# A change to a kernel

A Trainium2 kernel in Tile. Each change is traced through the code before it is run; then its result is given, and at the end why.

## The inputs

The reference program's inputs, by name, type and shape:

~~~text
x: float32 [4, 32, 128, 128]
L0_conv_norm1_w: float32 [1]
L0_conv_norm1_b: float32 [1]
L0_conv_Kcw: float32 [1, 32, 32, 17, 2]
L0_conv_Ksw: float32 [32, 1]
L0_conv_Qcw: float32 [1, 32, 32, 17, 2]
L0_conv_Qsw: float32 [32, 1]
L0_conv_Vcw: float32 [1, 32, 32, 17, 2]
L0_conv_Vsw: float32 [32, 1]
L0_conv_Pcw: float32 [32, 1, 64, 33, 2]
L0_conv_Psw: float32 [1, 32]
L0_conv_attn_w: float32 [1]
L0_conv_attn_b: float32 [1]
L0_conv_norm2_w: float32 [1]
L0_conv_norm2_b: float32 [1]
L0_conv_m0cw: float32 [1, 1, 64, 33, 2]
L0_conv_m0sw: float32 [1, 1]
L0_conv_m1cw: float32 [1, 1, 64, 33, 2]
L0_conv_m1sw: float32 [1, 1]
L0_conv_mon_w: float32 [1]
L0_conv_mon_b: float32 [1]
L1_attn_W1: float32 [256, 16]
L1_attn_b1: float32 [16]
L1_attn_w2: float32 [16, 1]
L1_attn_b2: float32 [1]
L1_ffn_router_w: float32 [128, 8]
L1_ffn_router_b: float32 [8]
L1_ffn_expert_w: float32 [8, 128, 128]
L1_ffn_expert_b: float32 [8, 128]
~~~

## The kernel

This version passes the check below. Parts that the changes do not touch are left out, as marked.

~~~python
import numpy as np
import concourse.bass as bass
import concourse.tile as tile
from concourse import mybir
from concourse.masks import make_identity
F32 = mybir.dt.float32
AF = mybir.ActivationFunctionType
ALU = mybir.AluOpType
AX = mybir.AxisListType
PSUM = bass.MemoryType.PSUM
P = 128
B, T, H, C = 4, 32, 128, 128
NH = 32
KX, KY = 64, 33
KA = 17
GI = 8
NPIX = H * C
A = 16
GROUP_SIZES = (6, 5, 5)
DSCALE = 128.0
NE = 8
IC = 1024
NB = IC // P
QC = 512
QB = QC // P
(N1W, N1B, AW, AB, N2W, N2B, MW, MB, S0, S1, B2) = range(11)
B1, W2, RB = 11, 27, 43
NSMALL = 51
# ... lines 29 to 59 left out
NX = 1 + 3 * KY
NCONST = 192 + 128 + 2 * NX + 32 + 4 + 96 + 64 + P + 32
NM = KX * KY
NK = 13
def _signs():
    groups = []
    a = 0
    for m in GROUP_SIZES:
        s = np.zeros((A + 1, 2**m), np.float32)
        for n in range(2**m):
            for i in range(m):
                s[a + i, n] = -1.0 if n >> i & 1 else 1.0
        groups.append(s)
        a += m
    groups[0][A] = 1.0
    return np.concatenate(groups, 1)
def _inv_std(nc, small, out, var, eps, nhalf):
    n = out.shape[1]
    ve = small.tile([P, n], F32, name="ve", tag=f"ve{n}")
    nc.vector.tensor_scalar(ve, var, eps, None, ALU.add)
    nc.gpsimd.tensor_tensor(out, ve, nhalf.to_broadcast([P, n]), ALU.pow)
def layer0(
    tc, x, kcw, qcw, vcw, pcw, m0cw, m1cw, mcol0, heads, small_row, by_p, inv_cols, dram, x1
):
    nc = tc.nc
    pools = [tc.tile_pool(name="l0_const", bufs=1), tc.tile_pool(name="l0_ps", bufs=2, space=PSUM)]
    pools.append(tc.tile_pool(name="l0_x", bufs=2))
    const, ps, images = (p.__enter__() for p in pools)
    def load(b):
        xt = images.tile([P, T, C], F32, name=f"x_{b}", tag="x")
        for g in range(0, T, GI):
            eng = nc.sync if g % 16 == 0 else nc.scalar
            eng.dma_start(out=xt[:, g : g + GI], in_=x[b, g : g + GI].rearrange("t w c -> w t c"))
        return xt
    loaded = load(0)
    cst = const.tile([P, NCONST], F32, name="cst")
    nc.sync.dma_start(out=cst, in_=by_p)
    icol = const.tile([2 * KY, P], F32, name="icol")
    nc.sync.dma_start(out=icol, in_=inv_cols)
    at = [0]
    def columns(n):
        at[0] += n
        return cst[:, at[0] - n : at[0]]
# ... lines 103 to 107 left out
    par = const.tile([P, NSMALL], F32, name="par")
    nc.sync.dma_start(out=par, in_=small_row.partition_broadcast(P))
    ident = const.tile([P, P], F32, name="ident")
    make_identity(nc, ident)
    mean_w = const.tile([P, P], F32, name="mean_w")
    nc.vector.memset(mean_w, 0.5 / P)
    one_of_8 = const.tile([P, 39], F32, name="one_of_8")
    nc.vector.memset(one_of_8, 0.0)
    nc.vector.memset(one_of_8[:, 7:8], 1.0)
    ones = const.tile([P, P], F32, name="ones")
    nc.vector.memset(ones, 1.0)
    mcw, energy, cross = [], [], []
    for n, src in enumerate((m0cw, m1cw)):
        t = const.tile([P, KY, 2], F32, name=f"mcw{n}_raw")
        m = const.tile([P, 2], F32, name=f"mcol{n}")
# ... lines 123 to 126 left out
        w = const.tile([P, 2, KY], F32, name=f"mcw{n}")
        nc.vector.tensor_copy(w, t.rearrange("p y r -> p r y"))
        mcw.append(w)
        sq = const.tile([P, 2, KY], F32, name=f"msq{n}")
        nc.vector.tensor_mul(sq, w, w)
        en = const.tile([P, KY], F32, name=f"energy{n}")
        nc.vector.tensor_tensor(en, sq[:, 0], sq[:, 1], ALU.add)
        lone = const.tile([P, 1], F32, name=f"lone{n}")
        nc.vector.tensor_scalar(lone, en[:, 0:1], 0.5, None, ALU.mult)
        nc.vector.tensor_scalar(en, en, 2.0, None, ALU.mult)
        h = const.tile([P, 2], F32, name=f"hermitian{n}")
# ... lines 138 to 140 left out
        cr = const.tile([P, KY], F32, name=f"cross{n}")
# ... lines 142 to 151 left out
    w_re = const.tile([P, KA, NH], F32, name="w_re")
    w_im = const.tile([P, KA, NH], F32, name="w_im")
    qk = const.tile([NH, NH], F32, name="qk")
    gb = const.tile([P, 2, 2, NM], F32, name="gb")
    hs = const.tile([NH, 4], F32, name="hs")
    nc.scalar.dma_start(out=hs, in_=heads)
    ks, qs, vs, psw = (hs[:, i : i + 1] for i in range(4))
    pv = const.tile([2 * NH, 1], F32, name="pv")
    nc.scalar.dma_start(out=pv[:NH], in_=heads[:, 2:3])
    nc.scalar.dma_start(out=pv[NH:], in_=heads[:, 2:3])
    psw2 = const.tile([2 * NH, 1], F32, name="psw2")
# ... lines 163 to 165 left out
    with tc.tile_pool(name="l0_prep", bufs=1) as prep:
        def padded(src, name):
            raw = prep.tile([NH, 32, KA, 2], F32, name=f"{name}_raw")
            nc.sync.dma_start(out=raw, in_=src)
            out = []
            for ri in range(2):
                t = prep.tile([NH, KX, KA], F32, name=f"{name}_{ri}")
# ... lines 173 to 175 left out
                c0 = prep.tile([NH, KX], F32, name=f"{name}_c0_{ri}")
# ... lines 177 to 189 left out
        t1 = prep.tile([NH, KX, KA], F32, name="t1")
        t2 = prep.tile([NH, KX, KA], F32, name="t2")
        wd = prep.tile([NH, KA, 2, KX], F32, name="wd")
# ... lines 193 to 197 left out
        ):
# ... lines 199 to 206 left out
            for y0 in range(0, KA, 16):
                n = min(16, KA - y0)
                pt = ps.tile([P, 16, NH], F32, name="pt", tag="a")
# ... lines 210 to 217 left out
        qk1 = prep.tile([NH, 1], F32, name="qk1")
        nc.vector.tensor_scalar(qk1, qs, ks, 128.0, ALU.mult, ALU.mult)
        qkd = prep.tile([NH, NH], F32, name="qkd")
        nc.vector.tensor_scalar(qkd, ident[:NH, :NH], qk1, None, ALU.mult)
        ones_n = prep.tile([NH, NH], F32, name="ones_n")
        nc.vector.memset(ones_n, 1.0)
        pq = ps.tile([NH, NH], F32, name="pq", tag="a")
        nc.tensor.matmul(pq, ones_n, qkd, start=True, stop=True)
        nc.vector.tensor_copy(qk, pq)
        pw = prep.tile([NH, KX, KY, 2], F32, name="pw")
        nc.sync.dma_start(out=pw, in_=pcw)
        p1 = prep.tile([NH, KX, KA], F32, name="p1")
        nc.vector.tensor_scalar(p1, pw[:, :, :KA, 0], psw, None, ALU.add)
        gd = dram.tile([2, NH, NM], F32, name="gd")
        for ri, (b, d, op) in enumerate(
            ((v_re, v_im, ALU.subtract), (v_im, v_re, ALU.add))
        ):
            g = prep.tile([NH, KX, KY], F32, name=f"g{ri}")
# ... lines 236 to 247 left out
    work = [
        tc.tile_pool(name="l0_big", bufs=1),
        tc.tile_pool(name="l0_grp", bufs=2),
        tc.tile_pool(name="l0_small", bufs=1),
# ... lines 252 to 255 left out
    def evacuate(out, in_):
        flip[0] ^= 1
        if flip[0]:
            nc.scalar.copy(out, in_)
        else:
            nc.vector.tensor_copy(out, in_)
    def per_image(name):
        return small.tile([P, T], F32, name=name, tag=name)
    def scalars(op, name, a, b):
        out = per_image(name)
        if isinstance(b, float) or b.shape[1] == 1:
            nc.vector.tensor_scalar(out, a, b, None, op)
        else:
            nc.vector.tensor_tensor(out, a, b, op)
        return out
    def inv_std(name, var, n=T):
        ve, r, t = (one(f"{name}{k}", n) for k in ("_ve", "", "_t"))
        nc.vector.tensor_scalar(ve, var, 1e-5, None, ALU.add)
        nc.scalar.activation(r, ve, AF.Ln)
        nc.scalar.activation(r, r, AF.Exp, scale=-0.5)
        nc.vector.tensor_mul(t, r, r)
        nc.vector.tensor_mul(t, t, ve)
        nc.vector.tensor_scalar(t, t, -0.5, 1.5, ALU.mult, ALU.add)
        nc.vector.tensor_mul(r, r, t)
        return r, ve
    def stats(name, st):
        pk = small.tile([P, 2, T], F32, name="pk", tag="pk")
        sq = small.tile([P, T, 2], F32, name="pk_sq", tag="pk_sq")
        nc.vector.tensor_tensor(pk[:, 0], st[:, :, 1], st[:, :, 4], ALU.add)
        nc.vector.tensor_tensor(pk[:, 1], st[:, :, 2], st[:, :, 5], ALU.add)
        nc.vector.tensor_mul(sq, st[:, :, 1::3], st[:, :, 1::3])
        nc.vector.scalar_tensor_tensor(
            pk[:, 1], pk[:, 1], 1.0 / 64, sq[:, :, 0], ALU.mult, ALU.add
        )
        nc.vector.tensor_tensor(pk[:, 1], pk[:, 1], sq[:, :, 1], ALU.add)
        m = ps.tile([P, 2, T], F32, name="m", tag="wide")
        nc.tensor.matmul(m, mean_w, pk, start=True, stop=True)
        mean, var = per_image(f"{name}_mean"), per_image(f"{name}_var")
        nc.vector.tensor_copy(mean, m[:, 0])
        nc.vector.tensor_mul(var, mean, mean)
        nc.vector.tensor_tensor(var, m[:, 1], var, ALU.subtract)
        return mean, var
    def forward(images, c1, c2, take, change=None):
        n = c1.shape[1]
        z = grp.tile([P, GI, 192], F32, name="z", tag="z")
        for k in range(0, GI, 2):
            pz = ps.tile([P, 2, 192], F32, name="pz", tag="a")
# ... lines 303 to 307 left out
        for k in range(0, GI, 4):
            px = ps.tile([P, 4, n], F32, name="px", tag="b")
# ... lines 310 to 313 left out
    def inverse(spec, take):
        for k in range(0, GI, 4):
            pv2 = ps.tile([2 * KY, 4, P], F32, name="pv2", tag="a")
            for j in range(4):
                nc.tensor.matmul(pv2[:, j], spec[:, k + j], inv, start=True, stop=True)
            v = grp.tile([2 * KY, 4, P], F32, name="v", tag="v", bufs=3)
            evacuate(v, pv2)
            four = ps.tile([P, 4, C], F32, name="four", tag="b")
            for j in range(4):
                nc.tensor.matmul(four[:, j], v[:, j], icol, start=True, stop=True)
            take(k, four)
    def logarithms():
        tc.keep_in_program_order(nc.scalar.preload_act_table_set("natural_log_exp_and_others"))
    logarithms()
    GROUPS = range(0, T, GI)
    def sums(name, matrix, src):
        m = ps.tile(list(src.shape), F32, name=name, tag="wide")
        nc.tensor.matmul(m, matrix, src, start=True, stop=True)
        return m
    def one(name, n=1):
        return small.tile([P, n], F32, name=name, tag=name)
    def image_sums(b, xt):
        rows8 = ps.tile([64, 4, C], F32, name="rows8", tag="wide")
        for g in GROUPS:
            xx2 = grp.tile([P, GI, C], F32, name="xx2", tag="pr", bufs=6)
# ... lines 339 to 349 left out
        ev = grp.tile([64, 4, C], F32, name="ev", tag="v", bufs=3)
        nc.scalar.copy(ev, rows8)
        s12 = ps.tile([P, 2, 512], F32, name="s12", tag="wide")[:, :, :T]
# ... lines 353 to 356 left out
        sv = small.tile([P, 2, T], F32, name="sv", tag="sv")
# ... lines 358 to 366 left out
        gr, _ = inv_std("gn_r", gv, 1)
        gs = one("gs")
        nc.vector.tensor_mul(gs, gm, gr)
        both = small.tile([P, 2, 32], F32, name="both", tag="both")
        nc.vector.tensor_scalar(both[:, 0], of_group, gr, None, ALU.mult)
        nc.vector.tensor_scalar(both[:, 1], of_group, gs, -1.0, ALU.mult, ALU.mult)
        by_group = small.tile([P, 2, 32], F32, name="by_group", tag="by_group")
        nc.vector.tensor_copy(by_group, sums("bg", ones, both))
        n = 1 + 2 * KY
        colg = small.tile([P, 2, n], F32, name="colg", tag="colg")
# ... lines 377 to 388 left out
        y12 = small.tile([P, 2, T], F32, name="y12", tag="y12")
# ... lines 390 to 400 left out
        yr, _ = inv_std("n1_r", yv)
# ... lines 402 to 404 left out
    for b in range(B):
        xt = loaded
# ... lines 407 to 410 left out
        xx = big.tile([P, T, n], F32, name=f"xx_{b}", tag="xx")
        for g in GROUPS:
            def scaled(k, px):
                i = slice(g + k, g + k + 4)
                nc.vector.tensor_tensor(
                    xx[:, i], px, ysc[:, i].unsqueeze(2).to_broadcast([P, 4, n]), ALU.mult
                )
            def less_mean(z):
                nc.vector.tensor_scalar(z[:, :, 0], z[:, :, 0], m128, None, ALU.subtract)
                nc.vector.tensor_scalar(z[:, :, P], z[:, :, P], m128, None, ALU.add)
            forward([xt[:, g + t] for t in range(GI)], colg[:, 0], colg[:, 1], scaled, less_mean)
        def xi_of(yy):
            return xx[:, :, 1 + yy]
        def xf_of(yy):
            return xx[:, :, 1 + KY + yy]
# ... lines 426 to 431 left out
        xd = dram.tile([T, 2, KX, KY], F32, name=f"xd_{b}")
# ... lines 433 to 437 left out
        xm = big.tile([P, 2 * KA, T], F32, name=f"xm_{b}", tag="rs")
        xp = ps.tile([P, KA, T], F32, name="xp", tag="wide")
# ... lines 440 to 446 left out
        so = ps.tile([T, T], F32, name="so", tag="wide")
# ... lines 448 to 452 left out
        sod = grp.tile([T, T, T], F32, name="sod", tag="pr", bufs=6)
# ... lines 454 to 459 left out
        sp = ps.tile([P, T, 16], F32, name="sp", tag="b")
        for yy in range(KA):
            xs_p = xp[:, yy].unsqueeze(2).to_broadcast(tt)
            xs_s = xm[:, yy].unsqueeze(2).to_broadcast(tt)
            pa = grp.tile(tt, F32, name="pa", tag="pr", bufs=6)
            pb = grp.tile(tt, F32, name="pb", tag="pr", bufs=6)
# ... lines 466 to 481 left out
        spt = grp.tile([P, T, 16], F32, name="spt", tag="v", bufs=3)
        nc.scalar.copy(spt, sp)
        nn = [2 * NH, T, 16]
        sc = ps.tile(nn, F32, name="sc", tag="wide")
# ... lines 486 to 500 left out
        ph = grp.tile(nn, F32, name="ph", tag="pr", bufs=6)
        mx = small.tile([2 * NH, 16], F32, name="mx", tag="mx")
# ... lines 503 to 505 left out
        sm = small.tile([2 * NH, 16], F32, name="sm", tag="mx")
# ... lines 507 to 509 left out
        prd = dram.tile([2, T, 16, T], F32, name=f"prd_{b}")
        pr = big.tile([P, 4, 2, T], F32, name=f"pr_{b}", tag="prob")
# ... lines 512 to 525 left out
        for h in range(2):
            r = slice(32 * h, 32 * h + 32)
            cm = ps.tile([P, T, 16], F32, name="cm", tag="a")
            nc.tensor.matmul(cm, pv[r].to_broadcast([NH, P]), ph[r], start=True, stop=True)
            cd = grp.tile([P, T, 16], F32, name="cd", tag="v", bufs=3)
# ... lines 531 to 535 left out
        bd = small.tile([P, 4, T], F32, name="bd", tag="bd")
# ... lines 537 to 542 left out
        q = big.tile([P, T, C], F32, name=f"q_{b}", tag="q")
        def skips(c0):
            px = ps.tile([P, 4, P], F32, name="pxt", tag="a")
            for k in range(4):
                for j in range(4):
                    nc.tensor.matmul(
                        px[32 * j : 32 * j + 32, k],
                        xt[:, :, c0 + 4 * k + j],
                        ident,
                        start=True,
                        stop=True,
                    )
            xq = grp.tile([P, 4, P], F32, name="xq", tag="v", bufs=3)
            for k in range(4):
                g = c0 // 4 + k
                nc.scalar.activation(
# ... lines 559 to 561 left out
                    bias=by_group[:, 1, g : g + 1],
                    scale=by_group[:, 0, g : g + 1],
                )
            sk = ps.tile([P, 16, T], F32, name="sk", tag="b")
# ... lines 566 to 570 left out
        rs = big.tile([P, KX, KY], F32, name=f"rs_{b}", tag="rs")
        at_c = 0
        for x0 in range(0, KX, NK):
            nk = min(NK, KX - x0)
            m = nk * KY
            po = ps.tile([P, NK * KY], F32, name="po", tag="a")[:, :m]
            for i in range(4):
                xb = grp.tile([P, 2, NK * KY], F32, name="xb", tag="xb", bufs=4)[:, :, :m]
# ... lines 579 to 586 left out
                xw = ps.tile([P, 2, 512], F32, name="xw", tag="wide")[:, :, :m]
                for r in range(2):
                    nc.scalar.copy(xw[:, r], xb[:, r])
                for k in range(2):
                    for ri in range(2):
                        u = grp.tile([P, 2, NK * KY], F32, name="u", tag="pr", bufs=6)[:, :, :m]
                        gk = gb[:, k, ri, x0 * KY : x0 * KY + m].unsqueeze(1).to_broadcast([P, 2, m])
                        if (2 * k + ri + 4 * i) % 8 in (1, 4, 6):
                            nc.gpsimd.tensor_tensor(u, xb, gk, ALU.mult)
                        else:
                            nc.vector.tensor_tensor(u, xw, gk, ALU.mult)
                        for r in range(2):
                            j = 2 * ri + r
                            nc.tensor.matmul(
                                po[32 * j : 32 * j + 32],
                                pr[:, i, k],
                                u[:, r],
                                start=i == 0 and k == 0,
                                stop=i == 3 and k == 1,
                            )
                if i % 2 and at_c < C:
                    skips(at_c)
                    at_c += 16
            nc.scalar.copy(rs[:, x0 : x0 + nk].rearrange("p x y -> p (x y)"), po)
        yf = big.tile([P, T, 2, KY], F32, name=f"yf_{b}", tag="spec")
        for y0 in range(0, KY, 8):
            n = min(8, KY - y0)
            py = ps.tile([P, 8, 2, T], F32, name="py", tag="b")
# ... lines 615 to 624 left out
        st = grp.tile([P, T, 6], F32, name="st", tag="st")
        for g in GROUPS:
            def add_p(k, four):
                i = slice(g + k, g + k + 4)
                nc.vector.tensor_tensor(q[:, i], q[:, i], four, ALU.add)
                for t in range(g + k, g + k + 4):
                    nc.vector.bn_stats(st[:, t], q[:, t])
            inverse(yf[:, g : g + GI].rearrange("p t r y -> p t (r y)"), add_p)
        qm, qv = stats("q", st)
        qr, _ = inv_std("q_r", qv)
        ra = scalars(ALU.mult, "ra", qr, par[:, AW : AW + 1])
        va = scalars(ALU.mult, "va", ra, ra)
        nc.vector.tensor_mul(va, va, qv)
        r2, _ = inv_std("r2", va)
        nc.vector.tensor_mul(r2, r2, ra)
        nc.vector.tensor_scalar(r2, r2, par[:, N2W : N2W + 1], None, ALU.mult)
        xr = xt
        def add_attention(g):
            for t in range(g, g + GI):
                nc.vector.scalar_tensor_tensor(
                    xr[:, t], q[:, t], ra[:, t : t + 1], xr[:, t], ALU.mult, ALU.add
                )
        def spectra(layer, src):
            w = mcw[layer]
            spec = big.tile([P, T, 2 * KY], F32, name="spec", tag="spec")
            sq = big.tile([P, T, KY], F32, name="sqx", tag="rs")
            shape = [P, 4, 2, KY]
            def over_modes(ri):
                return w[:, ri].unsqueeze(1).unsqueeze(1).to_broadcast(shape)
            def halves(t):
                return t.rearrange("p t (r y) -> p t r y", r=2)
            for g in GROUPS:
                def weighted(k, px):
                    i = slice(g + k, g + k + 4)
                    part = grp.tile([P, 4, 2 * KY], F32, name="part", tag="part", bufs=3)
                    nc.scalar.activation(sq[:, i], px[:, :, KY : 2 * KY], AF.Square)
                    nc.vector.tensor_tensor(
                        halves(spec[:, i]), halves(px[:, :, KY:]), over_modes(0), ALU.mult
                    )
                    nc.vector.tensor_tensor(
                        halves(part), halves(px[:, :, : 2 * KY]), over_modes(1), ALU.mult
                    )
                    nc.gpsimd.tensor_tensor(spec[:, i], spec[:, i], part, ALU.add)
                forward([src[:, g + t] for t in range(GI)], cols1[:, 1:], cols2[:, 1:], weighted)
            nc.vector.memset(spec[0:1, :, 0], 0.0)
            return spec, sq
        def weighed(name, sq, weights):
            t = big.tile([P, T, KY], F32, name="wsq", tag="xx")
            nc.vector.tensor_tensor(
                t, sq, weights.unsqueeze(1).to_broadcast([P, T, KY]), ALU.mult
            )
            s = per_image(f"{name}_s")
            nc.vector.tensor_reduce(s, t, AX.X, ALU.add)
            m = ps.tile([P, T], F32, name="ms", tag="wide")
            nc.tensor.matmul(m, ones, s, start=True, stop=True)
            out = per_image(name)
            nc.vector.tensor_copy(out, m)
            return out
        spec, sq = spectra(0, q)
        v0 = weighed("v0", sq, energy[0])
# ... lines 685 to 693 left out
        gl = big.tile([P, T, C], F32, name=f"g_{b}", tag="y")
        st = grp.tile([P, T, 6], F32, name="st", tag="st")
        for g in GROUPS:
            def gelu(k, four):
                for j in range(4):
# ... lines 699 to 702 left out
                    nc.scalar.activation(
# ... lines 704 to 706 left out
                        bias=hb[:, t : t + 1],
                        scale=hs0[:, t : t + 1],
                    )
                    nc.vector.bn_stats(st[:, t], gl[:, t])
            inverse(spec[:, g : g + GI], gelu)
            add_attention(g)
        logarithms()
        if b + 1 < B:
            normed = image_sums(b + 1, loaded)
        glm, glv = stats("gl", st)
        spec, sq = spectra(1, gl)
        v1 = weighed("v1", sq, energy[1])
        vc = weighed("vc", sq, cross[1])
        r1, _ = inv_std("r1", v1)
# ... lines 721 to 728 left out
        rm, _ = inv_std("rm", v1)
# ... lines 730 to 737 left out
        for g in GROUPS:
            i = slice(g, g + GI)
            for t in range(g, g + GI):
                nc.scalar.activation(
# ... lines 742 to 744 left out
                    bias=cq[:, t : t + 1],
                    scale=c2[:, t : t + 1],
                )
            nc.gpsimd.tensor_tensor(xr[:, i], xr[:, i], gl[:, i], ALU.add)
            def last(k, four):
                for j in range(4):
                    t = g + k + j
                    nc.vector.scalar_tensor_tensor(
                        xr[:, t], four[:, j], c3[:, t : t + 1], xr[:, t], ALU.mult, ALU.add
                    )
# ... lines 755 to 758 left out
def layer1(tc, x1, w1t_in, signs, vec17, expert_w, expert_b, router_w, small_row, out):
    nc = tc.nc
    nblk = T
    pools = [
        tc.tile_pool(name="l1_const", bufs=1),
        tc.tile_pool(name="l1_keys", bufs=2),
        tc.tile_pool(name="l1_work", bufs=2),
        tc.tile_pool(name="l1_small", bufs=2),
        tc.tile_pool(name="l1_ps", bufs=1, space=PSUM),
    ]
    const, keys, work, small, ps = (p.__enter__() for p in pools)
    tc.keep_in_program_order(nc.scalar.preload_act_table_set("natural_log_exp_and_others"))
    ident = const.tile([P, P], F32, name="ident1")
    make_identity(nc, ident)
    par = const.tile([P, NSMALL], F32, name="par1")
    nc.sync.dma_start(out=par, in_=small_row.partition_broadcast(P))
    nhalf = const.tile([P, 1], F32, name="nhalf1")
    nc.vector.memset(nhalf, -0.5)
    wr = const.tile([P, NE], F32, name="wr")
    nc.sync.dma_start(out=wr, in_=router_w)
    we = const.tile([P, NE, C], F32, name="we")
    nc.scalar.dma_start(out=we, in_=expert_w.rearrange("e d c -> d e c"))
    later = const.tile([P, 2, P], F32, name="later")
    nc.gpsimd.memset(later, 1.0)
    nc.gpsimd.affine_select(
        out=later,
        in_=later,
        compare_op=ALU.is_gt,
        fill=0.0,
# ... lines 788 to 791 left out
    rank = const.tile([P, NE], F32, name="rank")
    for e in range(NE):
        nc.vector.memset(rank[:, e : e + 1], float(NE - e))
    centre = const.tile([P, P + 1], F32, name="centre")
    nc.vector.tensor_scalar(centre[:, :P], ident, 1.0 / C, None, ALU.subtract)
    nc.vector.memset(centre[:, P:], 1.0 / C)
    def misc(name):
        return ps.tile([P, 512], F32, name=name, tag="m")
    mean = const.tile([P, P], F32, name="mean")
    nc.vector.memset(mean, 1.0 / C)
    eb = work.tile([P, NE, C], F32, name="eb", tag="xt", bufs=1)
# ... lines 803 to 806 left out
    for w, row in (
        (wr, par[:, RB : RB + NE]),
        (we[:, :4].rearrange("p e c -> p (e c)"), eb[:, :4].rearrange("p e c -> p (e c)")),
        (we[:, 4:].rearrange("p e c -> p (e c)"), eb[:, 4:].rearrange("p e c -> p (e c)")),
    ):
        n = w.shape[1]
        pm = misc("pm")[:, :n]
        nc.tensor.matmul(pm, mean, w, start=True, stop=True)
        nc.vector.tensor_tensor(w, w, pm, ALU.subtract)
        nc.vector.scalar_tensor_tensor(w, row, 1.0 / C, w, ALU.mult, ALU.add)
    sg = const.tile([A + 1, P], F32, name="sg")
    nc.sync.dma_start(out=sg, in_=signs)
    w1t = const.tile([A, 2, P], F32, name="w1t")
    nc.sync.dma_start(out=w1t, in_=w1t_in)
    v17 = const.tile([A + 1, 2], F32, name="v17")
    nc.sync.dma_start(out=v17, in_=vec17)
    mq, mk = (const.tile([P, P], F32, name=n) for n in ("mq", "mk"))
    for s, dst in ((0, mq), (1, mk)):
        pm = misc("pm")
        nc.tensor.matmul(pm[:, :P], w1t[:, s], sg[:A], start=True, stop=True)
        nc.vector.tensor_copy(dst, pm[:, :P])
    pv = misc("pv")
    nc.tensor.matmul(pv[:, :2], sg, v17, start=True, stop=True)
    sgv = const.tile([P, 2], F32, name="sgv")
    nc.vector.tensor_copy(sgv, pv[:, :2])
    one = const.tile([P, 1], F32, name="one1")
# ... lines 833 to 836 left out
    off = const.tile([P, 2], F32, name="off")
# ... lines 838 to 840 left out
    kmul = const.tile([P, 1], F32, name="kmul")
    nc.vector.tensor_scalar(kmul, sgv[:, 1:2], 1.0 / DSCALE, None, ALU.mult)
    NONE, SOME, KEEPS, KEPT, LATER = range(5)
    gap = (LATER, lambda: None)
    def norm_pieces(src, dst, nb):
        st = small.tile([P, NB, 6], F32, name="st", tag="ln_st", bufs=3)
        mv = small.tile([P, NB, 2], F32, name="mv", tag="ln_mv", bufs=3)
        r = small.tile([P, NB], F32, name="r", tag="ln_r", bufs=3)
        mr = small.tile([P, NB], F32, name="mr", tag="ln_mr", bufs=3)
        def stats(k0):
            for k in range(k0, k0 + 4):
                nc.vector.bn_stats(st[:, k], src[:, k])
        def scale():
            for k in range(nb):
                nc.vector.bn_aggr(mv[:, k], st[:, k])
            v = slice(0, nb)
            nc.gpsimd.tensor_scalar(r[:, v], mv[:, v, 1], 1e-5, None, ALU.add)
            nc.gpsimd.tensor_tensor(r[:, v], r[:, v], nhalf.to_broadcast([P, nb]), ALU.pow)
            nc.gpsimd.tensor_tensor(mr[:, v], mv[:, v, 0], r[:, v], ALU.mult)
            nc.gpsimd.tensor_scalar(mr[:, v], mr[:, v], 1.0, None, ALU.subtract)
        def apply(k0):
            for k in range(k0, k0 + 2):
                nc.gpsimd.tensor_scalar(
                    dst[:, k], src[:, k], r[:, k : k + 1], mr[:, k : k + 1], ALU.mult, ALU.subtract
                )
        pieces = [(NONE, lambda k=k: stats(k)) for k in range(0, nb, 4)] + [(NONE, scale)]
        return pieces + [(NONE, lambda k=k: apply(k)) for k in range(0, nb, 2)]
    def transpose_half(src, xt, h):
        pt = misc("pt")
        for j in range(4):
            nc.tensor.transpose(pt[:, j * P : (j + 1) * P], src[:, 4 * h + j, :], ident)
        nc.vector.tensor_copy(xt[:, h * 512 : (h + 1) * 512], pt)
    def prepare(b, i0, own):
        kx, ke, kf = own
        xc = work.tile([P, NB, C], F32, name="xc", tag="xc", bufs=4)
        nc.sync.dma_start(out=xc, in_=x1[b, i0 : i0 + NB].rearrange("t w c -> w t c"))
        own_kx = kx[:, i0 : i0 + NB]
        xt = work.tile([P, IC], F32, name="xt", tag="xt", bufs=1)
        qe, qf = (work.tile([P, IC], F32, name=n, tag=n, bufs=3) for n in ("qe", "qf"))
        def exchange(dst, src):
            nc.sync.dma_start(out=dst[:64], in_=src[64:])
            nc.sync.dma_start(out=dst[64:], in_=src[:64])
        def as_keys(h):
            i = slice(i0 * P + h * 512, i0 * P + (h + 1) * 512)
            pz = misc("pz")
            nc.tensor.matmul(pz, mk, xt[:, h * 512 : (h + 1) * 512], start=True, stop=True)
            nc.scalar.activation(ke[:, i], pz, AF.Exp, bias=kbias)
            ks = work.tile([P, 512], F32, name="ks", tag="ks", bufs=1)
            nc.gpsimd.tensor_scalar(ks, ke[:, i], kmul, None, ALU.mult)
            exchange(kf[:, i], ks)
        def as_queries(h):
            i = slice(h * 512, (h + 1) * 512)
            pz = misc("pz")
            nc.tensor.matmul(pz, mq, xt[:, i], start=True, stop=True)
            nc.scalar.activation(qe[:, i], pz, AF.Exp, bias=qbias)
            exchange(qf[:, i], qe[:, i])
        pieces = [(NONE, lambda: None)] * 2 + norm_pieces(xc, own_kx, NB)
        pieces += [gap] + [(SOME, lambda h=h: transpose_half(own_kx, xt, h)) for h in range(2)]
        for h in range(2):
            pieces.append((SOME, lambda h=h: as_keys(h)))
            pieces.append((SOME, lambda h=h: as_queries(h)))
        return (qe, qf), pieces
    def finish(b, i0, nb, att):
        fe = [P, nb, NE]
        def over_e(t):
            return t.unsqueeze(2).to_broadcast(fe)
        def stat(tag):
            return small.tile([P, NB], F32, name=tag, tag=tag)[:, :nb]
        xc = work.tile([P, NB, C], F32, name="xc", tag="xc", bufs=4)
        nc.sync.dma_start(out=xc[:, :nb], in_=x1[b, i0 : i0 + nb].rearrange("t w c -> w t c"))
        def attention(k0):
            pa = misc("pa")[:, : 2 * (C + 1)].rearrange("p (k c) -> p k c", c=C + 1)
            for k in range(2):
                q = (k0 + k) % QB * P
                nc.tensor.matmul(
                    pa[:, k], att[(k0 + k) // QB][:, q : q + P], centre, start=True, stop=True
                )
            rden = small.tile([P, 2, 1], F32, name="rden", tag="rden")
            nc.vector.tensor_scalar(rden, pa[:, :, C:], 1e-10, None, ALU.add)
            nc.vector.reciprocal(rden, rden)
            for k in range(2):
                nc.vector.scalar_tensor_tensor(
                    xc[:, k0 + k], pa[:, k, :C], rden[:, k], xc[:, k0 + k], ALU.mult, ALU.add
                )
        x2 = work.tile([P, NB, C], F32, name="x2", tag="x2", bufs=1)
        x2t = work.tile([P, IC], F32, name="x2t", tag="x2t")
        hot1, hot2, wgt = (
            small.tile([P, NB, NE], F32, name=n, tag=n)[:, :nb] for n in ("hot1", "hot2", "wgt")
# ... lines 929 to 931 left out
        def greatest(top, hot):
            pl, v = at["pl"], at["v"]
            nc.vector.tensor_reduce(top, pl, AX.X, ALU.max)
            nc.vector.tensor_tensor(v, pl, over_e(top), ALU.is_equal)
            nc.vector.tensor_tensor(v, v, rank.unsqueeze(1).to_broadcast(fe), ALU.mult)
            nc.vector.tensor_reduce(vm, v, AX.X, ALU.max)
            nc.vector.tensor_tensor(hot, v, over_e(vm), ALU.is_equal)
        def first():
            bank = misc("pl")
            at["pl"], at["v"] = (
                bank[:, i * nb * NE : (i + 1) * nb * NE].rearrange("p (k e) -> p k e", e=NE)
                for i in range(2)
            )
            pl = at["pl"]
            for k in range(nb):
                nc.tensor.matmul(pl[:, k], x2t[:, k * P : (k + 1) * P], wr, start=True, stop=True)
            greatest(top1, hot1)
            nc.vector.scalar_tensor_tensor(pl, hot1, -1e30, pl, ALU.mult, ALU.add)
        def second():
            greatest(top2, hot2)
            nc.gpsimd.tensor_tensor(top2, top2, top1, ALU.subtract)
        def share():
            nc.scalar.activation(top2, top2, AF.Exp)
            nc.scalar.activation(w1, top2, AF.Ln, bias=one)
            nc.scalar.activation(w1, w1, AF.Exp, scale=-1.0)
        def weights():
            nc.gpsimd.tensor_tensor(top2, top2, w1, ALU.mult)
            nc.gpsimd.tensor_tensor(hot1, hot1, over_e(w1), ALU.mult)
            nc.gpsimd.tensor_tensor(hot2, hot2, over_e(top2), ALU.mult)
            nc.gpsimd.tensor_tensor(wgt, hot1, hot2, ALU.add)
        def experts(k, e0):
            px = misc("px").rearrange("p (e c) -> p e c", c=C)
            nc.tensor.matmul(
                px, x2t[:, k * P : (k + 1) * P], we[:, e0 : e0 + 4], start=True, stop=True
            )
            for e in range(4):
                nc.vector.scalar_tensor_tensor(
                    xc[:, k], px[:, e], wgt[:, k, e0 + e : e0 + e + 1], xc[:, k], ALU.mult, ALU.add
                )
            if k == nb - 1 and e0:
                nc.sync.dma_start(
                    out=out[b, i0 : i0 + nb].rearrange("t w c -> w t c"), in_=xc[:, :nb]
                )
        pieces = [(NONE, lambda: None)] * 2
        pieces += [(SOME, lambda k=k: attention(k)) for k in range(0, nb, 2)]
        pieces += norm_pieces(xc, x2, nb)
        pieces += [gap] + [(SOME, lambda h=h: transpose_half(x2, x2t, h)) for h in range(nb // 4)]
        pieces += [(KEEPS, first), (KEPT, second), gap, (NONE, share), gap, (NONE, weights), gap]
        pieces += [
            (SOME, lambda k=k, e=e: experts(k, e)) for k in range(nb) for e in range(0, NE, 4)
        ]
        return pieces
    chunks = [(b, i0) for b in range(B) for i0 in range(0, nblk, NB)]
    units = []
    for c, (b, i0) in enumerate(chunks):
        for h in range(2):
            j0 = i0 + h * QB
            for jb in range(j0 + 1):
                units.append((c, h, 0, False, ((jb, 0, 0, QC),)))
            units.append((c, h, 2 * P, False, ((j0 + 2, 2 * P, 2 * P, QC),)))
            units.append((c, h, 0, True, ((j0 + 1, P, P, QC), (j0 + 3, 3 * P, 0, P))))
    state = {}
    sums = {}
    live = {}
    def begin(c):
        b, i0 = chunks[c]
        if i0 == 0:
            own = (keys.tile([P, nblk, C], F32, name=f"kx_{b}", tag="kx"),) + tuple(
                keys.tile([P, nblk * P], F32, name=f"{n}_{b}", tag=n) for n in ("ke", "kf")
            )
        else:
            own = state[c - 1][0]
        qs, pieces = prepare(b, i0, own)
        state[c] = (own, qs)
        return pieces
    def operands(u, part):
        c, h, _, _, parts = units[u]
        k, q = state[c][0][1 + part], state[c][1][part]
        for g, r0, n in ((0, 0, 64), (1, 64, 32), (2, 96, 32)):
            r0 = (r0 + 64 * part) % P
            for n_part, (jb, q0, c0, c1) in enumerate(parts):
                j = slice(jb * P, (jb + 1) * P)
                i = h * QC + q0
                yield g, n_part, c0, c1, k[r0 : r0 + n, j], q[r0 : r0 + n, i : i + c1 - c0]
    def products(u):
        todo = []
        if u < len(units):
            d = ps.tile([P, 3, 512], F32, name="d", tag="d")
            live[u, "d"] = d
            todo += [(d[:, g, c0:c1], g, p, k, q) for g, p, c0, c1, k, q in operands(u, 0)]
        if 0 <= u - 1 < len(units):
            n = ps.tile([P, 1, 512], F32, name="n0", tag="n0"), ps.tile(
                [P, 2, 512], F32, name="n1", tag="n1"
            )
            live[u - 1, "n"] = n
            dst = (n[0][:, 0], n[1][:, 0], n[1][:, 1])
            todo += [
                (dst[g][:, c0:c1], g, p, k, q) for g, p, c0, c1, k, q in operands(u - 1, 1)
            ]
        for o, _, _, k, q in sorted(todo, key=lambda t: (t[1] > 0, t[2])):
            nc.tensor.matmul(o, k, q, start=True, stop=True)
    def attend(u):
        c, h, _, is_last, parts = units[u]
        kx = state[c][0][0]
        if parts[0][0] == 0:
            sums[c, h] = ps.tile([P, 512], F32, name="po", tag="o")
        po = sums[c, h]
        e = live.pop((u, "e"))
        for jb, q0, c0, c1 in parts:
            nc.tensor.matmul(
                po[:, q0 : q0 + c1 - c0],
                kx[:, jb],
                e[:, c0:c1],
                start=jb == 0,
                stop=is_last and q0 > 2 * P,
                skip_group_check=True,
            )
        if is_last:
            att = work.tile([P, QC], F32, name="att", tag="att", bufs=6)
            nc.vector.tensor_copy(att, po)
            sums[c, h] = att
    first_unit = [min(u for u, v in enumerate(units) if v[0] == c) for c in range(len(chunks))]
    starts = [
        (max(0, first_unit[max(0, c - 2)] + 4) if c > 1 else 0, c, first_unit[c] - 1)
        for c in range(1, len(chunks))
    ]
    for _, piece in begin(0):
        piece()
    todo, end, ended, ending, keeper = [], 0, [], [], []
    with tc.manual_schedule():
        for u in range(len(units) + 4):
            products(u)
            if u < len(units):
                lo = units[u][2]
                r = work.tile([P, 3, QC], F32, name="r", tag="r", bufs=3)
                live[u, "r"] = r
                d = live.pop((u, "d"))
                nc.scalar.activation(r[:, :, lo:], d[:, :, lo:], AF.Ln, scale=1.0 / DSCALE)
            if 0 <= u - 1 < len(units):
                v = u - 1
                lo = units[v][2]
                r, n = live.pop((v, "r")), live.pop((v, "n"))
                for g, part in ((slice(0, 1), n[0]), (slice(1, 3), n[1])):
                    nc.vector.tensor_tensor(r[:, g, lo:], part[:, :, lo:], r[:, g, lo:], ALU.mult)
                e = work.tile([P, QC], F32, name="e", tag="e", bufs=5)
                live[v, "e"] = e
                nc.gpsimd.tensor_tensor(e[:, lo:], r[:, 0, lo:], r[:, 1, lo:], ALU.add)
                nc.gpsimd.tensor_tensor(e[:, lo:], e[:, lo:], r[:, 2, lo:], ALU.add)
            if u < len(units):
                lo = units[u][2]
                r = live[u, "r"]
                nc.scalar.activation(r[:, :, lo:], r[:, :, lo:], AF.Exp, scale=-1.0)
            if 0 <= u - 2 < len(units):
                c, h, lo, _, parts = units[u - 2]
                e = live[u - 2, "e"]
                nc.scalar.activation(e[:, lo:], e[:, lo:], AF.Exp)
                if parts[0][0] >= chunks[c][1] + h * QB:
                    own = e[:, lo : lo + len(parts) * P].rearrange("p (k c) -> p k c", c=P)
                    nc.gpsimd.tensor_tensor(own, own, later[:, : len(parts)], ALU.mult)
            if 0 <= u - 4 < len(units):
                attend(u - 4)
                c, h, _, is_last, _ = units[u - 4]
                if is_last and c == len(chunks) - 1:
                    b, i0 = chunks[c]
                    ending.append((b, i0 + h * QB, QB, [sums[c, h]]))
                elif is_last and h == 1:
                    ending.append((*chunks[c], NB, [sums[c, h] for h in range(2)]))
            if starts and u >= starts[0][0] and not todo:
                _, c, end = starts.pop(0)
                todo = begin(c)
            if ending and (not ended or len(ended) == 1 and len(ended[0]) <= 2 * NB):
                ended.append(finish(*ending.pop(0)))
            need = -(-len(todo) // max(1, end - u))
            pe, left = False, 2
            queues = sorted(ended, key=lambda p: len(p) <= 2 * NB)
            queues.insert(0 if len(todo) + 4 > end - u else 2, todo)
            for pieces in queues:
                n = max(need, 1) if pieces is todo else 2
                while pieces and n and (left or pieces is todo):
                    kind = pieces[0][0]
                    if kind == LATER:
                        pieces.pop(0)
                        break
                    if kind and (pe or n < 2 and pieces is not todo) and (need < 2 or pieces is not todo):
                        break
                    if kind in (SOME, KEEPS) and keeper and keeper[0] is not pieces:
                        break
                    pe = pe or kind > 0
                    if kind in (KEEPS, KEPT):
                        keeper = [pieces] if kind == KEEPS else []
                    pieces.pop(0)[1]()
                    n, left = n - 1, left - 1
            ended = [p for p in ended if p]
        while ended or ending:
            if ending and (not ended or len(ended) == 1 and len(ended[0]) <= 2 * NB):
                ended.append(finish(*ending.pop(0)))
            for pieces in ended:
                pieces.pop(0)[1]()
                while pieces and pieces[0][0] == KEPT:
                    pieces.pop(0)[1]()
            ended = [p for p in ended if p]
    for p in reversed(pools):
        p.__exit__(None, None, None)
def kernel(**inputs):
# ... lines 1136 to 1170 left out
    arrays = {f"in_{k}": np.ascontiguousarray(v) for k, v in arrays.items()}
    nc = bacc.Bacc("TRN2", target_bir_lowering=False, num_devices=1)
    t = {
        k[3:]: nc.dram_tensor(k, v.shape, mybir.dt.from_np(v.dtype), kind="ExternalInput").ap()
        for k, v in arrays.items()
    }
    out = nc.dram_tensor("out", (B, T, H, C), F32, kind="ExternalOutput").ap()
    with tile.TileContext(nc) as tc, tc.tile_pool(
        name="dram", bufs=1, space=bass.MemoryType.DRAM
    ) as dram:
        x1 = dram.tile([B, T, H, C], F32, name="x1")
# ... lines 1182 to 1194 left out
    r = run_bass_kernel_spmd(nc, [arrays], core_ids=[0])
    return r.results[0]["out"]
~~~

## The check

Each version is built for the chip and then run in the instruction-level simulator with its race detector on. The run must end, and the outputs must be finite and agree with the reference within bounds. A version can fail by a data race, a semaphore race, a deadlock, NaN or inf, wrong values, a read of memory that it has not written, or a refusal by the build. The simulator fills memory that was never written with NaN and refuses most reads of bytes that still belong to an earlier tile. Tile gives a tile its slot at its first write; tiles of one tag take their slots in the order in which the code first writes them, while other ready work may be reordered; a deadlock over slots is found when the kernel is built. The race detector takes semaphore waits and drains, with what follows from them, as order. Queue order serves between TensorE's matmuls and transposes, except in the row-tile case below; on another engine it does not order a compute instruction's write after an earlier compute instruction's read, whatever the distance. It also counts as data races, when nothing orders them, two engines on one PSUM bank and 32-partition quadrant, reads included; two matmuls from different row tiles of one tiling mode into one bank and quadrant; and two Pool instructions in which different Q7 cores both read or both write the same 16 partitions, the cores being counted from each operand's start partition. A wait on an engine's compute instruction covers its earlier compute instructions. Most reads of SBUF or PSUM bytes last written under another tensor's name are refused, padding included.

## Change 1, to the kernel above

~~~diff
--- before.py
+++ after.py
@@ -841,36 +841,42 @@
     kmul = const.tile([P, 1], F32, name="kmul")
     nc.vector.tensor_scalar(kmul, sgv[:, 1:2], 1.0 / DSCALE, None, ALU.mult)
     NONE, SOME, KEEPS, KEPT, LATER = range(5)
-    gap = (LATER, lambda: None)
-    def norm_pieces(src, dst, nb):
+    gap = (LATER, 0.0, 0.0, lambda: None)
+    def norm_pieces(src, dst, nb, beside=True):
         st = small.tile([P, NB, 6], F32, name="st", tag="ln_st", bufs=3)
         mv = small.tile([P, NB, 2], F32, name="mv", tag="ln_mv", bufs=3)
         r = small.tile([P, NB], F32, name="r", tag="ln_r", bufs=3)
         mr = small.tile([P, NB], F32, name="mr", tag="ln_mr", bufs=3)
+        engine = nc.gpsimd if beside else nc.vector
         def stats(k0):
+            for k in range(k0, k0 + 2):
+                nc.vector.bn_stats(st[:, k], src[:, k])
+        def aggregate(k0):
             for k in range(k0, k0 + 4):
-                nc.vector.bn_stats(st[:, k], src[:, k])
+                nc.vector.bn_aggr(mv[:, k], st[:, k])
         def scale():
-            for k in range(nb):
-                nc.vector.bn_aggr(mv[:, k], st[:, k])
             v = slice(0, nb)
-            nc.gpsimd.tensor_scalar(r[:, v], mv[:, v, 1], 1e-5, None, ALU.add)
+            engine.tensor_scalar(r[:, v], mv[:, v, 1], 1e-5, None, ALU.add)
             nc.gpsimd.tensor_tensor(r[:, v], r[:, v], nhalf.to_broadcast([P, nb]), ALU.pow)
-            nc.gpsimd.tensor_tensor(mr[:, v], mv[:, v, 0], r[:, v], ALU.mult)
-            nc.gpsimd.tensor_scalar(mr[:, v], mr[:, v], 1.0, None, ALU.subtract)
+            engine.tensor_tensor(mr[:, v], mv[:, v, 0], r[:, v], ALU.mult)
+            engine.tensor_scalar(mr[:, v], mr[:, v], 1.0, None, ALU.subtract)
         def apply(k0):
             for k in range(k0, k0 + 2):
-                nc.gpsimd.tensor_scalar(
+                engine.tensor_scalar(
                     dst[:, k], src[:, k], r[:, k : k + 1], mr[:, k : k + 1], ALU.mult, ALU.subtract
                 )
-        pieces = [(NONE, lambda k=k: stats(k)) for k in range(0, nb, 4)] + [(NONE, scale)]
-        return pieces + [(NONE, lambda k=k: apply(k)) for k in range(0, nb, 2)]
+        sums = [(NONE, 0.6, 0.0, lambda k=k: stats(k)) for k in range(0, nb, 2)]
+        after = [(NONE, 0.6, 0.0, lambda k=k: aggregate(k)) for k in range(0, nb, 4)]
+        after += [gap, (NONE, 0.0, 2.3, scale), gap]
+        for k in range(0, nb, 2):
+            after += [(NONE, 0.0, 1.6, lambda k=k: apply(k)), gap]
+        return sums, after
     def transpose_half(src, xt, h):
         pt = misc("pt")
         for j in range(4):
             nc.tensor.transpose(pt[:, j * P : (j + 1) * P], src[:, 4 * h + j, :], ident)
         nc.vector.tensor_copy(xt[:, h * 512 : (h + 1) * 512], pt)
-    def prepare(b, i0, own):
+    def prepare(b, i0, own, beside):
         kx, ke, kf = own
         xc = work.tile([P, NB, C], F32, name="xc", tag="xc", bufs=4)
         nc.sync.dma_start(out=xc, in_=x1[b, i0 : i0 + NB].rearrange("t w c -> w t c"))
@@ -894,12 +900,13 @@
             nc.tensor.matmul(pz, mq, xt[:, i], start=True, stop=True)
             nc.scalar.activation(qe[:, i], pz, AF.Exp, bias=qbias)
             exchange(qf[:, i], qe[:, i])
-        pieces = [(NONE, lambda: None)] * 2 + norm_pieces(xc, own_kx, NB)
-        pieces += [gap] + [(SOME, lambda h=h: transpose_half(own_kx, xt, h)) for h in range(2)]
+        load = [(NONE, 0.0, 0.0, lambda: None), gap] * 2
+        sums, after = norm_pieces(xc, own_kx, NB, beside)
+        pieces = [(SOME, 0.7, 0.0, lambda h=h: transpose_half(own_kx, xt, h)) for h in range(2)]
         for h in range(2):
-            pieces.append((SOME, lambda h=h: as_keys(h)))
-            pieces.append((SOME, lambda h=h: as_queries(h)))
-        return (qe, qf), pieces
+            pieces.append((SOME, 0.0, 1.6, lambda h=h: as_keys(h)))
+            pieces.append((SOME, 0.0, 0.0, lambda h=h: as_queries(h)))
+        return (qe, qf), load + sums + after, pieces
     def finish(b, i0, nb, att):
         fe = [P, nb, NE]
         def over_e(t):
@@ -972,13 +979,20 @@
                 nc.sync.dma_start(
                     out=out[b, i0 : i0 + nb].rearrange("t w c -> w t c"), in_=xc[:, :nb]
                 )
-        pieces = [(NONE, lambda: None)] * 2
-        pieces += [(SOME, lambda k=k: attention(k)) for k in range(0, nb, 2)]
-        pieces += norm_pieces(xc, x2, nb)
-        pieces += [gap] + [(SOME, lambda h=h: transpose_half(x2, x2t, h)) for h in range(nb // 4)]
-        pieces += [(KEEPS, first), (KEPT, second), gap, (NONE, share), gap, (NONE, weights), gap]
+        pieces = [(NONE, 0.0, 0.0, lambda: None), gap] * 2
+        sums, after = norm_pieces(xc, x2, nb)
+        for k in range(0, nb, 2):
+            pieces += [(SOME, 1.1, 0.0, lambda k=k: attention(k)), sums[k // 2]]
+        pieces += after
         pieces += [
-            (SOME, lambda k=k, e=e: experts(k, e)) for k in range(nb) for e in range(0, NE, 4)
+            (SOME, 0.7, 0.0, lambda h=h: transpose_half(x2, x2t, h)) for h in range(nb // 4)
+        ]
+        pieces += [(KEEPS, 1.4, 0.0, first), (KEPT, 1.2, 0.2, second), gap]
+        pieces += [(NONE, 0.0, 0.0, share), gap, (NONE, 0.0, 1.1, weights), gap]
+        pieces += [
+            (SOME, 1.4, 0.0, lambda k=k, e=e: experts(k, e))
+            for k in range(nb)
+            for e in range(0, NE, 4)
         ]
         return pieces
     chunks = [(b, i0) for b in range(B) for i0 in range(0, nblk, NB)]
@@ -993,7 +1007,7 @@
     state = {}
     sums = {}
     live = {}
-    def begin(c):
+    def begin(c, beside=True):
         b, i0 = chunks[c]
         if i0 == 0:
             own = (keys.tile([P, nblk, C], F32, name=f"kx_{b}", tag="kx"),) + tuple(
@@ -1001,9 +1015,9 @@
             )
         else:
             own = state[c - 1][0]
-        qs, pieces = prepare(b, i0, own)
+        qs, norm, pieces = prepare(b, i0, own, beside)
         state[c] = (own, qs)
-        return pieces
+        return norm, pieces
     def operands(u, part):
         c, h, _, _, parts = units[u]
         k, q = state[c][0][1 + part], state[c][1][part]
@@ -1047,7 +1061,7 @@
                 skip_group_check=True,
             )
         if is_last:
-            att = work.tile([P, QC], F32, name="att", tag="att", bufs=6)
+            att = work.tile([P, QC], F32, name="att", tag="att", bufs=5)
             nc.vector.tensor_copy(att, po)
             sums[c, h] = att
     first_unit = [min(u for u, v in enumerate(units) if v[0] == c) for c in range(len(chunks))]
@@ -1055,9 +1069,12 @@
         (max(0, first_unit[max(0, c - 2)] + 4) if c > 1 else 0, c, first_unit[c] - 1)
         for c in range(1, len(chunks))
     ]
-    for _, piece in begin(0):
-        piece()
-    todo, end, ended, ending, keeper = [], 0, [], [], []
+    norm, pieces = begin(0, beside=False)
+    norm_1, todo = begin(1, beside=False)
+    for piece in norm + pieces + norm_1:
+        piece[-1]()
+    starts.pop(0)
+    end, ended, ending, keeper = first_unit[1] - 1, [], [], []
     with tc.manual_schedule():
         for u in range(len(units) + 4):
             products(u)
@@ -1073,21 +1090,31 @@
                 r, n = live.pop((v, "r")), live.pop((v, "n"))
                 for g, part in ((slice(0, 1), n[0]), (slice(1, 3), n[1])):
                     nc.vector.tensor_tensor(r[:, g, lo:], part[:, :, lo:], r[:, g, lo:], ALU.mult)
-                e = work.tile([P, QC], F32, name="e", tag="e", bufs=5)
-                live[v, "e"] = e
+                if v % 2 == 0:
+                    pair = work.tile([P, 2, QC], F32, name="e", tag="e", bufs=3)
+                    live[v, "e_pair"] = pair
+                live[v, "e"] = e = pair[:, v % 2]
                 nc.gpsimd.tensor_tensor(e[:, lo:], r[:, 0, lo:], r[:, 1, lo:], ALU.add)
                 nc.gpsimd.tensor_tensor(e[:, lo:], e[:, lo:], r[:, 2, lo:], ALU.add)
             if u < len(units):
                 lo = units[u][2]
                 r = live[u, "r"]
                 nc.scalar.activation(r[:, :, lo:], r[:, :, lo:], AF.Exp, scale=-1.0)
-            if 0 <= u - 2 < len(units):
-                c, h, lo, _, parts = units[u - 2]
-                e = live[u - 2, "e"]
-                nc.scalar.activation(e[:, lo:], e[:, lo:], AF.Exp)
-                if parts[0][0] >= chunks[c][1] + h * QB:
-                    own = e[:, lo : lo + len(parts) * P].rearrange("p (k c) -> p k c", c=P)
-                    nc.gpsimd.tensor_tensor(own, own, later[:, : len(parts)], ALU.mult)
+            if 0 <= u - 2 < len(units) and (u % 2 or u - 2 == len(units) - 1):
+                both = [v for v in (u - 3, u - 2) if v // 2 == (u - 2) // 2]
+                e0 = live[both[0], "e_pair"]
+                if len(both) == 2 and not any(units[v][2] for v in both):
+                    nc.scalar.activation(e0, e0, AF.Exp)
+                else:
+                    for v in both:
+                        own = live[v, "e"][:, units[v][2] :]
+                        nc.scalar.activation(own, own, AF.Exp)
+                for v in both:
+                    c, h, lo, _, parts = units[v]
+                    if parts[0][0] >= chunks[c][1] + h * QB:
+                        own = live[v, "e"][:, lo : lo + len(parts) * P]
+                        own = own.rearrange("p (k c) -> p k c", c=P)
+                        nc.gpsimd.tensor_tensor(own, own, later[:, : len(parts)], ALU.mult)
             if 0 <= u - 4 < len(units):
                 attend(u - 4)
                 c, h, _, is_last, _ = units[u - 4]
@@ -1098,37 +1125,36 @@
                     ending.append((*chunks[c], NB, [sums[c, h] for h in range(2)]))
             if starts and u >= starts[0][0] and not todo:
                 _, c, end = starts.pop(0)
-                todo = begin(c)
+                todo = sum(begin(c), [])
             if ending and (not ended or len(ended) == 1 and len(ended[0]) <= 2 * NB):
                 ended.append(finish(*ending.pop(0)))
-            need = -(-len(todo) // max(1, end - u))
-            pe, left = False, 2
+            hurry = sum(p[0] in (SOME, LATER) for p in todo) + 2 > end - u
             queues = sorted(ended, key=lambda p: len(p) <= 2 * NB)
-            queues.insert(0 if len(todo) + 4 > end - u else 2, todo)
+            queues.insert(0 if hurry else 2, todo)
+            pe, dve, pool = False, 0.0, 0.0
             for pieces in queues:
-                n = max(need, 1) if pieces is todo else 2
-                while pieces and n and (left or pieces is todo):
-                    kind = pieces[0][0]
+                while pieces:
+                    kind, t_dve, t_pool, piece = pieces[0]
                     if kind == LATER:
                         pieces.pop(0)
                         break
-                    if kind and (pe or n < 2 and pieces is not todo) and (need < 2 or pieces is not todo):
+                    if kind and pe or dve + t_dve > 1.8 or pool and pool + t_pool > 1.7:
                         break
                     if kind in (SOME, KEEPS) and keeper and keeper[0] is not pieces:
                         break
-                    pe = pe or kind > 0
+                    pe, dve, pool = pe or kind > 0, dve + t_dve, pool + t_pool
                     if kind in (KEEPS, KEPT):
                         keeper = [pieces] if kind == KEEPS else []
-                    pieces.pop(0)[1]()
-                    n, left = n - 1, left - 1
+                    pieces.pop(0)
+                    piece()
             ended = [p for p in ended if p]
         while ended or ending:
             if ending and (not ended or len(ended) == 1 and len(ended[0]) <= 2 * NB):
                 ended.append(finish(*ending.pop(0)))
             for pieces in ended:
-                pieces.pop(0)[1]()
+                pieces.pop(0)[-1]()
                 while pieces and pieces[0][0] == KEPT:
-                    pieces.pop(0)[1]()
+                    pieces.pop(0)[-1]()
             ended = [p for p in ended if p]
     for p in reversed(pools):
         p.__exit__(None, None, None)
~~~

### Trace

1. Hunks in order.
 - `gap` and every piece become 4-tuples (kind, DVE time, Pool time, function). `norm_pieces` splits stats by 2, adds `aggregate`, takes `engine` = Pool or Vector, and returns `sums, after`.
 - `prepare` takes `beside` and returns three values; its `load` list holds no-ops and gaps.
 - `finish` interleaves `attention(k)` with `sums[k // 2]`.
 - `begin` returns two lists. `att` goes from bufs 6 to 5.
 - The prologue runs chunk 0 wholly and chunk 1's norm; `todo` keeps chunk 1's transposes, keys and queries.
 - `e` becomes a pair tile [P, 2, QC], bufs 3, with one Exp at odd `u` for a pair whose units both have lo 0.
 - The picker uses time budgets and `hurry` instead of `need`.

2. Tuple consumers. The prologue uses `piece[-1]()`, the picker unpacks four names, the tail uses `pop(0)[-1]()`, and `hurry` reads `p[0]`. `sum(begin(c), [])` joins a tuple of two lists. `load` is `[x, gap] * 2`, four entries. Inside `norm_pieces` the local `sums` shadows nothing that `attend` uses; `finish`'s local `sums` also stays local, since it never reads the outer dictionary. All arities close.

3. Norm for nb=8: stats at 0,2,4,6; aggregate at 0,4; scale; apply at 0,2,4,6. For nb=4: stats at 0,2 and aggregate at 0. `aggregate` covers k0..k0+3, all written by stats earlier in the list. In `finish`, `attention(k)` writes xc[k], xc[k+1], then `sums[k // 2]` reads those two. Index k//2 runs 0..3, matching. Data flow holds.

4. Vector form of norm: `tensor_scalar`, `tensor_tensor` and a two-pointer-scalar `tensor_scalar` on SBUF fp32 are legal; POW stays on Pool. Cross-engine waits come from Tile, which generates all semaphores by the language's tables. This closes.

5. Slots in the prologue. `begin(0)` takes xc, xt (bufs 1), qe, qf (bufs 3). `begin(1)` is called before chunk 0's pieces run. The xc DMA of chunk 1 is its first write: xc slot 2 of 4. xt of chunk 1 is first written in its `transpose_half`, inside the loop, after chunk 0's last xt read. `own` for chunk 1 (i0=8) is `state[0][0]`, set by `begin(0)`. The ln tags have bufs 3; two are used. Shared tag `xt` with `eb` (bufs 1) precedes. Order of first writes follows code order.

6. Chunk 1's deadline. Units per half: j0+1 plus 2. Chunk 0: h=0, j0=0: 1+2 = 3; h=1, j0=4: 5+2 = 7; so first_unit[1] = 10, end = 9. Chunk 1: j0=8: 11, j0=12: 15; first_unit[2] = 36. Chunk 2: 19+23 = 42, first_unit[3] = 78. Chunk 3: 27+31 = 58; image 136, total 544.
 At u=0, todo is 6 SOME pieces; hurry: 6+2 > 9 is false. No ended queue exists, so one SOME per u (second breaks on `kind and pe`). u=0..5 finish all six. Operands for unit 10 are read in `products(10)`, and as_keys and as_queries are done at u=5. Closes.

7. Later starts: starts[0] becomes c=2, start = first_unit[0]+4 = 4, end = 35. At u=4, todo still has 2, so the start waits for `not todo`: popped at u=6. Its norm has gaps: load 2 gaps, then 4 stats, 2 aggregates, gap, scale, gap, 4×(apply, gap), 6 SOME. LATER count 2+2+4 = 8, SOME 6: 14. hurry at 16 > end-u. With hurry todo goes first. Each u clears at least one LATER or SOME: stats of 0.6: three fit 1.8 in exact arithmetic. In floating point 0.6+0.6+0.6 = 1.7999999999999998, not above 1.8. Either way progress costs an extra trip or so. Hurry's slack is 2.
 Trip count when first: no-op, no-op (two trips), stats×3, then stat+agg×2+gap, scale+gap, 4 applies, 6 SOME = 2+1+1+1+4+6 = 15 trips. Hurry begins at end-u < 16, so at end-u = 15, trips u..end-1 = 15 and end itself is also available, since products(end+1) is the first read. Fits.

8. Can a block stop the hurried todo? `kind in (SOME, KEEPS) and keeper and keeper[0] is not pieces` blocks todo while another list holds the keeper between `first` and `second`. That keeper list is next: `second` has kind KEPT, runs the following trip if pe is clear and dve 1.2 fits; todo blocked sets no pe. One lost trip per held keeper, and at most two finish lists. Todo first in line means `first` can run only on a trip where todo left pe unused, such as norm trips; so at most a couple of trips are lost. Is 'second' starved? With todo first and its stats at 1.8, `second` waits, but todo moves on to its SOME piece, is blocked, and `second` then runs. No starvation. The slack of 1 plus the stat trip... 15 trips, available u = end-15..end, 16 trips; one loss fits.
 More loss would need a late non-hurry start. Chunk 2: start 6, end 35, 29 trips while competing only with finish(0), which begins after unit 9 attends at u=13; by then todo has gone far. Chunk 3: start first_unit[1]+4 = 14, end 77. Windows are wide (≥26 trips), and todo is usually served in lulls. Chunk 4: start 40, end 135. Chunk 5: first_unit[3]+4 = 82, end 145; chunk 6: start 140, end 171. Chunk 5 must finish before chunk 6 starts; it does by 145.

9. Finish rate matters for xc bufs 4, att 5, x2 bufs 1. Tightest: chunk 4 lasts 10 units (136–145), chunk 5 26. Finish(c) queue: attention 4 + transposes 2 + first, second + experts 16 = 24 PE pieces, plus gaps. Chunk 3 ends at u=139, chunk 4 at 149, chunk 5 at 175. `finish` for the next starts when the previous has ≤16 left. Each trip takes one PE piece at most, so chunk 3's list takes about 24–35 trips from 139, to about 174, with prepare(6) in 140–171 adding 6. Chunk 4's finish begins when 16 remain, about 155–160.

10. att slots: 2 per chunk. Chunk 3's two are freed once its attentions run (about 145). Chunk 4's at u≈142, 149; chunk 5's at first half end, unit 146+10 = 156, u=160, and at 175. Live at 160: chunk 4's two (until their attentions) plus one; under 5. The sixth first write is the first to reuse a slot; as the att tiles are read in order, the writer of att #n needs att #n-5 read. att for chunk 5 h=1 (#11) needs #6 (chunk 3 h=0), long past. For the deadlock, code order decides: attention(c) must precede, in code, the write five later, i.e. by the time of chunk c+2's second half for h=0, c+3's first for h=1. Chunk 4 h=0 (#8) needs release by #13 (chunk 6 h=1, u≈218). Holds. For the end, the last chunk makes two lists of one att each. Closes.

11. xc slots: 4 with prepare and finish. Finishes take at most two open (`len(ended) == 1`), prepare one. xc from prepare is read in apply. A fourth remains. Order of first writes is the DMA at begin or finish. With two finishes A, B and prepare C, the next could be prepare D only once todo is empty, i.e. C done. A finish begins only when one is left. So A could still be open while B, C, D came between: A,B, C, D, then E = prepare while A unfinished. That needs two full prepares during A's life. A is ≤16 left when B starts; the list sort puts long lists first (`len <= 2*NB` False sorts before True). Hence B (long) is preferred over A's tail of experts. In B's norm trips (no pe) A's experts with dve 1.4 can go. B becomes short after its 24 PE pieces fall to 16, then A is ahead by stable order. Prepares are spaced at least one chunk apart (D starts at a chunk's start+4), so A ends well before two prepares. Closes.

12. x2 (bufs 1): B's apply writes x2 after A's transposes; A has ≤16 pieces, hence for nb=8 only experts, so its x2 reads are past; for nb=4 A's transpose can be the next piece, still ahead of B's apply. hot/wgt tiles in `small` bufs 2: two lists, fits. x2t bufs 2. `rden` fine. ln tags bufs 3: A, B, todo: a fourth list's st is written only after reuse of an earlier one whose applies are done; A with B open has finished norm. Fits.

13. `e` pairs. v even allocates at u=v+1 and writes half 0; v odd uses `pair` from the previous trip. First: v=0 at u=1, v=1 at u=2. Exp condition: u odd; u=3: both = [0, 1], since (u-2)//2 = 0. u=3, e0 = live[0]. Unit 1 has lo: chunk 0 h=0 units are lo 0, 256, 0; so unit 1 has units[v][2] = 256 and separate Exps run. Unit 0's attend is at u=4, after u=3. Unit 1 at u=5. Even u=2 does nothing; its exp comes at 3. At u=4, no exp; at u=5: u-2 = 3, both [2,3]; attend(2) at u=6. Good.
 Last: 544 units, even, v=543 odd: u=545 odd, both [542,543]. The end clause `u - 2 == len-1` is the same trip. Loop runs to 547: attend(543) at u=547. Fine.
 When u=2+even, `(u-3, u-2)` at even u only matters at the end; unused.

14. Unwritten halves: joint Exp over e0 needs both halves full; `not any(units[v][2])` makes lo 0 for both. For the last-of-half unit with lo 0, parts are (P..QC at 0) and 3P at 0..P? Part 1: q0=P, c0=P, c1=512; part 2: q0=384, c0=0, c1=128. So columns 0..512 all covered. Good. `live[both[0], "e"]` is popped by attend only at v+4; the Exp at v+3 (even) or v+2 (odd) precedes.

15. Slots of e, 3 pairs: pair j first written at u=2j+1; pair j-3 is last read by attend(2j-5) at u=2j-1. Earlier in code, so the slot frees. Mask: Pool reads `later` after the Exp; parts len 1 or 2 fit `later[P,2,P]`. For unit lo=256, own = columns 256..384: same as before. `r` slots: r[v] last read at u=v+1, unchanged.

16. Partially written `pair`: attend reads e[:, c0:c1] only written columns. Release of `pair` comes from all accessors; `live[v,"e_pair"]` is never popped but is only a Python reference. Space: e 5×2 KiB = 10 to 3×4 = 12 KiB; att 12 to 10. Net zero per partition.

17. PSUM `misc` tag m: bufs 1 here, and `pl` keeps its bank from `first` to `second`. The keeper bars SOME of others. In the same list, after `first` comes `second` immediately. The KEEPS rule sets pe, so `second` waits a trip. Between, others' SOME are barred. In the tail, `first` is followed by KEPT at once. If the main loop ends with a keeper set, its list's head is KEPT, and another list earlier in `ended` could run a SOME in the tail: `for pieces in ended: pieces.pop(0)[-1]()`. At u=547 the last trips: attend(543) adds the last half's ending. Could `first` run at exactly u=547 in a list placed second? The old code has the same tail, and chunk 15's first half started at u about 516 with nb=4; at most two lists. Lists of nb=4 have 2+2+... total: 4 load, 4, aggregate 1, gap, scale, gap, 4, 1 transpose, first, second, gap... ,8 experts. The half ending at unit 512 (attend 516) has 31 trips until 547, competing with finish(14), which started at about u=489 (first_unit 486+... chunk 14 ends unit 485). So finish(14) runs 489 to about 525; the nb=4 list starts once ≤16 remain, about 516–520, reaching `first` near 530–537. It is past by 547. Its position is alone or after. No clash.

18. The manual order and engine queues: under manual scheduling code order is the queue order, so a deadlock needs a wait on later code. At u odd the ScalarE order is Ln(u), Exp(-)(u), Exp pair; the pair waits for Pool adds at this u-1 and earlier. Pool mask follows Pool adds. No cycle.

19. Values: same arithmetic; mr = mean·r − 1, then src·r − mr. Ordering of stats does not alter results. The list test `len <= 2*NB` counts gaps, yet for nb=8 experts are still the last 16, so the meaning at 16 holds.

20. Forecast. The riskiest new accesses are the joint Exp over both halves, closed by `not any(units[v][2] for v in both)`, and the prepare deadline, closed by `hurry` with 15 trips against 16. The residue is a keeper delay or a slot cycle in the shorter chunks. The version is likely to pass.

Verdict before the run: it passes the check (chance of passing: 80 in 100).

### Result

The version read memory that it had not written, or went out of bounds.

~~~text
RuntimeError: Attempt to read data for sbuf tensor qe_16725 (id: 1884) accessed memory that's potentially conflicting with
  - qe_13260 (line 885, 
~~~

## Why change 1 failed

Another version passed the same check. Against the failing version (the hunks that bear on the fault; 2 others are left out):

~~~diff
--- before.py
+++ after.py
@@ -1128,7 +1118,7 @@
                 todo = sum(begin(c), [])
             if ending and (not ended or len(ended) == 1 and len(ended[0]) <= 2 * NB):
                 ended.append(finish(*ending.pop(0)))
-            hurry = sum(p[0] in (SOME, LATER) for p in todo) + 2 > end - u
+            hurry = sum(p[0] in (SOME, LATER) for p in todo) + 6 > end - u
             queues = sorted(ended, key=lambda p: len(p) <= 2 * NB)
             queues.insert(0 if hurry else 2, todo)
             pe, dve, pool = False, 0.0, 0.0
~~~

`products(u)` reads the query tile through `k, q = state[c][0][1 + part], state[c][1][part]`. A `qe` is written only when the `as_queries` pieces are popped. The message names a read of one `qe` over bytes still held by an earlier one (tag `qe`, `bufs=3`). So a unit's products were issued before their queries were made.

The change removed `need = -(-len(todo) // max(1, end - u))`, which raised the pieces taken per trip and, at `need` 2 or more, waived the one-PE limit. Its replacement takes at most one SOME piece or one gap per trip. A preparation needs 15 trips, with `as_queries(0)` in the 13th, but `hurry` starts with 16 left. Nothing enforces `end`: a keeper can `break` todo, and a begin waits for `not todo`. If chunk 4 empties only at 135, chunk 5 begins at 136 and has 10 trips before unit 146 reads. Which chunk missed is not printed; this example was not run.

`+ 6` starts the rush four trips earlier. It cures this schedule but is a margin, not a guarantee. Rule: a tile must be written, in code order, before it is read (check text and message). A chip would be harmed: by code order the matmul takes stale queries.

The trace in hindsight. Step 8 found the right place and closed it wrongly: "15 trips, available u = end-15..end, 16 trips; one loss fits", although it had just granted that "at most a couple of trips are lost", then "Chunk 5 must finish before chunk 6 starts; it does by 145". The second was asserted; todo sits last at `queues.insert(0 if hurry else 2, todo)`, so a preparation may linger until its own hurry.

Step 8 also took the starts of chunks 3 to 6 from `first_unit` alone: "Chunk 5: first_unit[3]+4 = 82", although `if starts and u >= starts[0][0] and not todo:` can delay it. Then only the previous chunk's length remains, 10 units for chunk 4, against the 15 trips step 7 had counted. "Windows are wide (≥26 trips)" is therefore false as a bound. No step asked what the removed `need` had forced. Step 20 named the deadline among the riskiest accesses yet treated 15 against 16 as closing it, and left only a keeper delay or a slot cycle as residue. Step 7's "Each u clears at least one LATER or SOME" is false by its own count, since the trip of three stats clears neither. Step 11's "Prepares are spaced at least one chunk apart" repeats step 8's error: after a late list the next begin follows as soon as `todo` is empty. Step 10 is unaffected by this; the fault lies in `qe`, not `att`.

To carry over. When a piece scheduler's forced catch-up is replaced by per-trip budgets, count trips to the first read from the latest possible begin, including a begin delayed by the previous list, and check that something enforces the deadline.
